# A change to a kernel

A Trainium2 kernel in Tile. Each change is traced through the code before it is run; then its result is given, and at the end why.

## The inputs

From the reference program:

~~~python
kernel_name = 'mk_perceiver_d2_seqx_r2_9e5c8c'
~~~

The reference program's inputs, by name, type and shape:

~~~text
x: float32 [8, 64, 512]
ctx_1024: float32 [8, 1601, 512]
mask_BxS2_bf1: bool [8, 1601]
L0_xattn_Wq: float32 [1024, 512]
L0_xattn_Wkv: float32 [2048, 512]
L0_xattn_Wout: float32 [512, 1024]
L0_xattn_b_out: float32 [512]
L0_attn_q_w: float32 [1024, 512]
L0_attn_k_w: float32 [256, 512]
L0_attn_v_w: float32 [256, 512]
L0_attn_o_w: float32 [512, 1024]
L0_attn_dw_r: float32 [512, 1, 7]
L0_attn_pw_r: float32 [512, 512]
L0_attn_dw_i: float32 [512, 1, 7]
L0_attn_pw_i: float32 [512, 512]
L0_attn_gate_w: float32 [512, 512]
L0_attn_alpha_raw: float32 [1]
L0_ffn_W_proj: float32 [512, 512]
L0_ffn_b_proj: float32 [512]
L0_ffn_W_gate: float32 [512, 8]
L0_ffn_W1: float32 [8, 512, 2048]
L0_ffn_b1: float32 [8, 2048]
L0_ffn_ln1_g: float32 [8, 2048]
L0_ffn_ln1_b: float32 [8, 2048]
L0_ffn_W2: float32 [8, 2048, 512]
L0_ffn_b2: float32 [8, 512]
L0_ffn_ln_g: float32 [512]
L0_ffn_ln_b: float32 [512]
L1_xattn_Wq: float32 [512, 512]
L1_xattn_bq: float32 [512]
L1_xattn_Wk: float32 [512, 512]
L1_xattn_bk: float32 [512]
L1_xattn_Wv: float32 [512, 512]
L1_xattn_bv: float32 [512]
L1_xattn_Wp: float32 [512, 512]
L1_xattn_bp: float32 [512]
L1_xattn_q_gamma: float32 [32]
L1_xattn_q_beta: float32 [32]
L1_xattn_k_gamma: float32 [32]
L1_xattn_k_beta: float32 [32]
L1_attn_Wq: float32 [512, 512]
L1_attn_Wk: float32 [512, 512]
L1_attn_Wv: float32 [512, 512]
L1_attn_u: float32 [16, 32]
L1_attn_v: float32 [16, 32]
L1_attn_Wo: float32 [512, 512]
L1_attn_bo: float32 [512]
L1_ffn_w1: float32 [2048, 512]
L1_ffn_b1: float32 [2048]
L1_ffn_w2: float32 [512, 2048]
L1_ffn_b2: float32 [512]
~~~

## The kernel

This version passes the check below. Parts that the changes do not touch are left out, as marked.

~~~python
from contextlib import ExitStack
import numpy as np
import concourse.bass as bass
import concourse.tile as tile
from concourse import mybir
from concourse.bass import ds, ts
from concourse.masks import make_identity
F32 = mybir.dt.float32
BF16 = mybir.dt.bfloat16
U8 = mybir.dt.uint8
U32 = mybir.dt.uint32
AF = mybir.ActivationFunctionType
ALU = mybir.AluOpType
AX = mybir.AxisListType
PSUM = bass.MemoryType.PSUM
DRAM = bass.MemoryType.DRAM
P = 128
B, S, D = 8, 64, 512
NT = B * S // P
DC = D // P
# ... lines 21 to 24 left out
FMAX = float(np.finfo(np.float32).max)
# ... lines 26 to 92 left out
NPAIR = LAST // 2
# ... lines 94 to 101 left out
def l0_xattn(K, x, d, ternary, kept):
    tc, nc = K.tc, K.nc
    with ExitStack() as es:
        wp = es.enter_context(tc.tile_pool(name="a_w", bufs=1))
        cp = es.enter_context(tc.tile_pool(name="a_ctx", bufs=NPAIR))
        dp = es.enter_context(tc.tile_pool(name="a_d", bufs=1, space=DRAM))
# ... lines 108 to 124 left out
        def load_columns(b, half=0):
            pairs = []
            for i in range(NPAIR):
                q = cp.tile([P, 7, QH], F32, tag="pair", name="ctxT")
# ... lines 129 to 138 left out
            if not half:
                for i, q in enumerate(pairs):
                    tc.keep_in_program_order(nc.sync.dma_start(kept[b][:, i], q))
            return pairs
        def load_rows(b):
            pairs = []
            for i in range(NPAIR):
                q = cp.tile([P, 7, QH], F32, tag="pair", name="ctx")
# ... lines 147 to 174 left out
                    ps = ps_m.tile([P, HALF], F32, tag="mm", name="vt_ps")
# ... lines 176 to 181 left out
                ps = ps_m.tile([P, QH], F32, tag="mm", name="vl_ps")
# ... lines 183 to 199 left out
            ps = ps_m.tile([P, HALF], F32, tag="mm", name="kl_ps")
# ... lines 201 to 210 left out
            ps = ps_m.tile([P, NG, B], F32, tag="mm", name="kkT_ps")
# ... lines 212 to 216 left out
            ps = ps_m.tile([P, NG, S], F32, tag="mm", name="row_ps")
# ... lines 218 to 254 left out
                ps = ps_m.tile([P, DC, P], F32, tag="mm", name="xt_ps")
# ... lines 256 to 270 left out
                ps = ps_m.tile([P, HALF], F32, tag="mm", name="q_ps")[:, :REST]
# ... lines 272 to 276 left out
                ps = ps_m.tile([P, HALF], F32, tag="mm", name="row_ps")[:, :REST]
# ... lines 278 to 281 left out
                    pair = [ps_m.tile([P, HALF], F32, tag="mm", name="qk_ps")[:, :REST] for _ in range(2)]
# ... lines 283 to 330 left out
                pair = [(ps_m.tile([P, DC, 2, S], F32, tag="mm", name="qk_ps") if j else bank([P, DC, 2, S], "qk_ps")) for _ in range(2)]
# ... lines 332 to 365 left out
        ps = ps_m.tile([P, B * NK], F32, tag="mm", name="m_ps")
# ... lines 367 to 379 left out
            ternary.scales(ps_m.tile([P, 16], F32, tag="mm", name="w_ps"), ones[:, 0:1])
# ... lines 381 to 470 left out
                ps = ps_m.tile([P, HALF], F32, tag="mm", name="s_ps")
# ... lines 472 to 518 left out
            ps = ps_m.tile([P, 4, P], F32, tag="mm", name="m_ps")
# ... lines 520 to 523 left out
            ps = ps_m.tile([P, HALF], F32, tag="mm", name="top_ps")
# ... lines 525 to 527 left out
        def softmax(s, top, tail):
            parts = []
            nc.vector.tensor_sub(tail[:TAIL], tail[:TAIL], top[:TAIL])
            nc.scalar.activation(tail[:TAIL], tail[:TAIL], AF.Exp)
            for k in range(0, LAST, 2):
                n = 2
                nc.vector.tensor_sub(s[:, k : k + n], s[:, k : k + n], top.unsqueeze(1).to_broadcast([P, n, HALF]))
                nc.scalar.activation(s[:, k : k + n], s[:, k : k + n], AF.Exp)
# ... lines 536 to 605 left out
            sums = ps_m.tile([P, NG // 2, S], F32, tag="mm", name="sum_ps")
# ... lines 607 to 610 left out
            ps = ps_m.tile([P, NG // 2, S], F32, tag="mm", name="v_ps")
# ... lines 612 to 627 left out
        def load_out():
            weights = []
            for k in range(0, NG, 3):
                w = cp.tile([P, 7, QH], F32, tag="pair", name="wo")[:, :6, :]
# ... lines 632 to 638 left out
            ps = ps_m.tile([P, D], F32, tag="mm", name="o_ps")
# ... lines 640 to 646 left out
        before = mixed = projection = None
# ... lines 648 to 678 left out
                finish()
                project()
                mixed = step - 1, attend(b0, half0, before, load_rows(b0))
            if step < 2 * B:
                before = softmax(s, top, tail)
            if step == 0:
                values_of_tails(left)
                keys_of_left(left, qT1)
            if step == 3:
                some(5 * NG)
                aside = of_weights()
        finish()
        project()
        for _ in aside:
            pass
NLOW = 4
NHIGH = 29
KS = 7
PADL = NHIGH + KS - 1
def fourier_constants():
    n = np.arange(S)
    f = np.arange(S // 2 + 1)
    ang = 2 * np.pi * ((f[:, None] * n[None, :]) % S) / S
    fwd = np.stack([np.cos(ang), -np.sin(ang)])
    w = np.where((f == 0) | (f == S // 2), 1.0, 2.0)[:, None] / S
    inv = np.stack([w * np.cos(ang), -w * np.sin(ang)])
    inv[1, 0] = inv[1, S // 2] = 0.0
    conv = np.zeros((2, S, 2, 2, PADL))
    ihigh = np.zeros((2, 2, 64, 2, S))
    mix = np.zeros((2, S, 2, S))
    spread = np.zeros((NT, 2, NT, 64))
    for b in range(2):
        at = slice(b * NHIGH, (b + 1) * NHIGH)
        for part in range(2):
            conv[b, :, part, b, KS - 1 :] = fwd[part, NLOW:].T
            ihigh[:, part, at, b, :] = inv[part, NLOW:]
            mix[b, :, b, :] += fwd[part, NLOW:].T @ inv[part, NLOW:]
        for t in range(NT):
            spread[t, b, t, at] = 1.0
    low = np.zeros((B, S, B, 2, NLOW))
    ilow = np.zeros((B, 2, NLOW, B, S))
    for b in range(B):
        for part in range(2):
            low[b, :, b, part] = fwd[part, :NLOW].T
            ilow[b, part, :, b] = inv[part, :NLOW]
    group = np.arange(64) // NLOW
    apart = np.where(group[:, None] == group[None, :], 0.0, -FMAX)
    f32 = {
        "c_conv": conv.reshape(P, 4 * PADL),
        "c_mix": mix.reshape(P, P),
        "c_ihigh": ihigh.transpose(0, 2, 1, 3, 4).reshape(P, 2 * P),
        "c_spread": spread.reshape(B, NT * 64),
        "c_low": low.reshape(NT, P, 64),
        "c_ilow": np.tile(ilow.reshape(64, B * S), (2, 1)),
        "c_twice": np.tile(np.eye(64), (2, 1)),
        "c_apart": np.concatenate([apart, apart]),
    }
    return {k: v.astype(np.float32) for k, v in f32.items()}
def l0_attn(K, x, d, after_loads, fold):
    tc, nc = K.tc, K.nc
    with ExitStack() as es:
        cp = es.enter_context(tc.tile_pool(name="b_c", bufs=1, side="right", reuse_waits="tile"))
        xp = es.enter_context(tc.tile_pool(name="b_x", bufs=1, side="right", reuse_waits="tile"))
        stp = es.enter_context(tc.tile_pool(name="b_st", bufs=2, side="right", reuse_waits="tile"))
        wp = es.enter_context(tc.tile_pool(name="b_w", bufs=1, reuse_waits="tile"))
        bp = es.enter_context(tc.tile_pool(name="b_b", bufs=1, reuse_waits="tile"))
        rp = es.enter_context(tc.tile_pool(name="b_r", bufs=2, reuse_waits="tile"))
        pm = es.enter_context(tc.tile_pool(name="b_ps", bufs=4, space=PSUM))
        ph = es.enter_context(tc.tile_pool(name="b_psh", bufs=4, space=PSUM))
        def weight(pool, name, shape, src):
            t = pool.tile(shape, F32, tag=name, name=name)
            nc.sync.dma_start(t, src)
            return t
        def const(name):
            a = d[name]
            return weight(cp, name, list(a.shape), a)
        def chunked(name):
            a = d[name]
            return weight(wp, name, [P, DC, a.shape[1]], a.rearrange("(c p) n -> p c n", p=P))
        low = weight(cp, "c_low", [P, NT, 64], d["c_low"].rearrange("t p n -> p t n"))
# ... lines 759 to 765 stand in the diff
        nc.sync.dma_start(raw, d["L0a_alpha"].unsqueeze(0).partition_broadcast(P))
        ow = weight(wp, "L0a_ow", [P, 4, 2, D], d["L0a_ow"].rearrange("c h p n -> p c h n"))
        pw = [chunked("L0a_pwrT"), chunked("L0a_pwiT")]
        mix, ilow = const("c_mix"), const("c_ilow")
        ihigh = weight(cp, "c_ihigh", [P, 2, P], d["c_ihigh"].rearrange("p (r n) -> p r n", r=2))
        xn = xp.tile([P, NT, D], F32, tag="xn", name="xn")
        K.layernorm(stp, x, xn)
        def half(i):
            return ds(64 * (i % 2), 64)
        after_loads(bp)
        xl = bp.tile([P, D], F32, tag="xl", name="xl")
        ps = pm.tile([P, D], F32, tag="mm", name="xl_ps")
        for t in range(NT):
            nc.tensor.matmul(ps[half(t)], lhsT=low[:, t, :], rhs=xn[:, t, :], start=t < 2, stop=t >= 2)
        nc.vector.tensor_copy(xl, ps)
        wide = [P, DC * 2 * NT * 2 * PADL]
        xc = bp.tile(wide, F32, tag="xc", name="xc").rearrange(
            "p (c r t b l) -> p c r t b l", c=DC, r=2, t=NT, b=2
        )
        def channels(c):
            for t in range(NT):
                ps = pm.tile([P, 2, 2, 2, PADL], F32, tag="mm", name="xc_ps")
                for i in range(2):
                    nc.tensor.matmul(
                        ps[:, i].rearrange("p r b l -> p (r b l)"),
                        lhsT=xn[:, t, ts(c + i, P)],
                        rhs=conv,
                        start=True,
                        stop=True,
                    )
                for i in range(2):
                    K.copy(xc[:, c + i, :, t], ps[:, i])
        channels(0)
        xlT = bp.tile([P, DC, 64], F32, tag="xlT", name="xlT")
        ps = pm.tile([P, DC, 64], F32, tag="mm", name="xlT_ps")
# ... lines 801 to 808 stand in the diff
        ps = pm.tile([P, D], F32, tag="mm", name="q_ps")
        for c in range(DC):
            for h in range(2):
                nc.tensor.matmul(
                    ps[half(h)], lhsT=xlT[:, c, :], rhs=qw[:, c, ts(h, D)], start=c == 0, stop=c == DC - 1
                )
        nc.scalar.mul(q, ps, 64**-0.5)
        channels(2)
        ps = pm.tile([P, 4, 2, 64], F32, tag="mm", name="qT_ps")
        for g in range(4):
            nc.tensor.transpose(ps[:, g].rearrange("p a n -> p (a n)"), q[:, ts(g, P)], K.ident)
        for h in range(2):
            r = half(h)
            nc.scalar.copy(
                qb[r, :, r].rearrange("p (a g) n -> p a g n", a=2), ps[r].rearrange("p g a n -> p a g n")
            )
        v = bp.tile([64, 256], F32, tag="v", name="v")
        k = bp.tile([P, 4, 2, 64], F32, tag="k", name="k")[64:]
        ps = pm.tile([P, 256], F32, tag="mm", name="kv_ps")
        for c in range(DC):
            for h, w in enumerate((vw, kw)):
                nc.tensor.matmul(ps[half(h)], lhsT=xlT[:, c, :], rhs=w[:, c, :], start=c == 0, stop=c == DC - 1)
        nc.vector.tensor_copy(
            k, ps[64:].rearrange("p (g n) -> p g n", n=64).unsqueeze(2).to_broadcast([64, 4, 2, 64])
        )
        nc.scalar.copy(v, ps[:64])
        kT = bp.tile([P, 4, 64], F32, tag="kT", name="kT")
        ps = pm.tile([P, 4, 64], F32, tag="mm", name="kT_ps")
        for g in range(4):
            nc.tensor.transpose(ps[:, g, :], k[:, g].rearrange("p a n -> p (a n)"), K.ident[64:, 64:])
        nc.vector.tensor_copy(kT, ps)
        s = bp.tile([P, NG, 64], F32, tag="s", name="s")
        ps = pm.tile([P, NG, 64], F32, tag="mm", name="s_ps")
        for g in range(NG):
# ... lines 843 to 857 stand in the diff
        nc.vector.tensor_scalar_mul(fused, xl, alpha[:, 1:2])
        p = pairs_attend(
            K, bp, pm, s, rs, [v[:, ds(64 * (g // 2), 64)] for g in range(NG)], 64, shared=True
        )
        pT = bp.tile([P, 4, P], F32, tag="pT", name="pT")
        ps = pm.tile([P, 4, P], F32, tag="mm", name="pT_ps")
        for i in range(4):
            nc.tensor.transpose(ps[:, i, :], p[:, ts(i, 2), :].rearrange("p g e -> p (g e)"), K.ident)
        nc.vector.tensor_copy(pT, ps)
        ps = pm.tile([P, D], F32, tag="mm", name="a_ps")
        for n in range(8):
            nc.tensor.matmul(
                ps[half(n)],
                lhsT=pT[:, n // 2, half(n)],
                rhs=ow[:, n // 2, n % 2, :],
                start=n < 2,
                stop=n >= 6,
            )
        nc.vector.scalar_tensor_tensor(fused, ps, alpha[:, 0:1], fused, ALU.mult, ALU.add)
        fold(pm, "mm")
        z = bp.tile([P, DC, 2, NT, 64], F32, tag="z", name="z")
        nc.gpsimd.memset(z.rearrange("p c r t n -> p (c r t) n")[:, :, 2 * NHIGH :], 0.0)
        hs = [[ph.tile([P, D], F32, tag="h", name="h_ps") for _ in range(2)] for _ in range(2)]
        for c in range(DC):
            for part in range(2):
                y = rp.tile([P, B, NHIGH], F32, tag="y", name="y", bufs=4)
                src = xc[:, c, part].rearrange("p t b l -> p (t b) l")
                for j in range(KS):
                    w = dw[:, c, part, j : j + 1]
                    if j == 0:
                        nc.scalar.mul(y, src[:, :, ds(j, NHIGH)], w)
                    else:
                        nc.vector.scalar_tensor_tensor(y, src[:, :, ds(j, NHIGH)], w, y, ALU.mult, ALU.add)
                nc.scalar.activation(
                    z[:, c, part, :, : 2 * NHIGH], y.rearrange("p (t b) l -> p t (b l)", b=2), AF.Gelu
                )
                for u in range(2):
                    nc.tensor.matmul(
                        hs[u][part],
                        lhsT=z[:, c, part, ts(u, 2), :].rearrange("p t n -> p (t n)"),
                        rhs=pw[part][:, c, :],
                        start=c == 0,
                        stop=c == DC - 1,
                    )
        a = bp.tile(wide, F32, tag="xc", name="a")[:, : 4 * D].rearrange("p (u r n) -> p u r n", u=2, r=2)
# ... lines 903 to 909 stand in the diff
            ys = [pm.tile([P, D], F32, tag="mm", name="y_ps") for _ in range(2)]
            for i in range(2):
                nc.tensor.matmul(ys[i], lhsT=ilow[:, ts(2 * u + i, P)], rhs=fused, start=True, stop=False)
            for i in range(2):
                nc.tensor.matmul(ys[i], lhsT=mix, rhs=xn[:, 2 * u + i, :], start=False, stop=False)
            for part in range(2):
                for i in range(2):
                    r = ds(64 * i, 64)
                    nc.tensor.matmul(
                        ys[i], lhsT=ihigh[r, part, :], rhs=a[r, u, part, :], start=False, stop=part == 1
                    )
            for i in range(2):
                nc.vector.tensor_add(x[:, 2 * u + i, :], x[:, 2 * u + i, :], ys[i])
def softmax_rows(K, pool, s):
    nc = K.nc
    shape = list(s.shape)
    m = pool.tile([P, NG], F32, tag="sm_m", name="sm_m")
    rs = pool.tile([P, NG], F32, tag="sm_rs", name="sm_rs")
    nc.vector.tensor_reduce(m, s, AX.X, ALU.max)
    nc.vector.tensor_sub(s, s, m.unsqueeze(2).to_broadcast(shape))
    nc.scalar.activation(s, s, AF.Exp)
    nc.vector.tensor_reduce(m, s, AX.X, ALU.add)
    nc.vector.reciprocal(rs, m)
    return rs
def pairs_attend(K, pool, psum, s, rs, vs, e, shared):
    nc = K.nc
    pT = pool.tile([64, NG, P], F32, tag="pa_pT", name="pa_pT")
    for g in range(0, NG, 4):
        ps = psum.tile([P, 4, P], F32, tag="mm", name="pa_t")
        for i in range(4):
            nc.tensor.transpose(ps[:64, i, :], s[:, g + i, :], K.ident)
        K.copy(pT[:, ds(g, 4), :], ps[:64])
    o = pool.tile([P, NG, e], F32, tag="pa_o", name="pa_o")
    ps = psum.tile([P, NG, 64], F32, tag="mm", name="pa_ps")
    for g in range(NG):
        nc.tensor.matmul(ps[:, g, :], lhsT=pT[:, g, :], rhs=vs[g], start=True, stop=True)
    own_heads(K, o, ps, rs, e, shared)
    return o
def own_heads(K, o, ps, rs, e, shared=False):
    if shared:
        K.nc.vector.tensor_mul(o, ps, rs.unsqueeze(2).to_broadcast([P, NG, e]))
        return
    for h in range(2):
        r = ds(64 * h, 64)
        K.nc.vector.tensor_mul(
            o[r], ps[r, :, ds(e * h, e)], rs[r].unsqueeze(2).to_broadcast([64, NG, e])
        )
E_ = 8
HID = 2048
CAP = 128
def routing_constants():
    i = np.arange(P)
    return {
        "c_before": (i[:, None] < i[None, :]).astype(np.float32),
        "c_slot": np.broadcast_to(i.astype(np.float32), (P, P)),
        "c_order": np.broadcast_to((E_ - np.arange(E_)).astype(np.float32), (P, NT, E_)),
    }
class Experts:
    MORE = 2
    def __init__(self, K, pool, d):
        self.K, self.pool, self.d = K, pool, d
        self.more = None
        self.held = {}
    def load_projection(self, gate):
        nc, d = self.K.nc, self.d
        self.wg, self.folded, self.bias = gate
        nc.sync.dma_start(self.wg, d["L0f_gate"].rearrange("(c p) n -> p c n", p=P))
        self.turned, self.wpj = (self.pool.tile([P, DC, 512], F32, tag="w2", name=n) for n in ("wpT", "wpj"))
        for t, name in (self.turned, "L0f_WpT"), (self.wpj, "L0f_Wp"):
            nc.sync.dma_start(t, d[name].rearrange("(c p) n -> p c n", p=P))
    def fold(self, psum, tag):
        nc = self.K.nc
        ps = psum.tile([P, 512], F32, tag=tag, name="gate_ps")
        for i in range(DC):
            for c in range(DC):
                nc.tensor.matmul(
                    ps[:, ts(i, E_)], lhsT=self.turned[:, c, ts(i, P)], rhs=self.wg[:, c, :E_],
                    start=c == 0, stop=c == DC - 1,
                )
        for c in range(DC):
            nc.tensor.matmul(
                ps[:E_, 64:65], lhsT=self.wg[:, c, :E_], rhs=self.wg[:, c, E_:], start=c == 0, stop=c == DC - 1
            )
        nc.vector.tensor_copy(self.folded.rearrange("p c e -> p (c e)"), ps[:, : DC * E_])
        nc.vector.tensor_scalar_mul(self.bias, self.K.ident[:E_, :E_], ps[:E_, 64:65])
    def place(self, i, tag):
        pool = self.pool if self.more is None or i % (4 + self.MORE) < 4 else self.more
        return pool.tile([P, DC, 512], F32, tag=tag, name=tag)
    def load(self, e):
        if e >= E_:
            return
        nc, d = self.K.nc, self.d
        w1, w2 = [], []
        for n in range(4):
            t = self.place(4 * e + n, "w1")
            nc.sync.dma_start(t, d["L0f_W1"][e, :, ts(n, 512)].rearrange("(c p) n -> p c n", p=P))
            w1.append(t)
        for n in range(4):
            t = self.pool.tile([P, DC, 512], F32, tag="w2", name="w2")
            nc.sync.dma_start(t, d["L0f_W2"][e, ts(n, 512), :].rearrange("(c p) n -> p c n", p=P))
            w2.append(t)
        self.held[e] = w1, w2
def l0_ffn(K, x, d, experts, slots, done, ahead):
    tc, nc = K.tc, K.nc
    with ExitStack() as es:
        wp = es.enter_context(tc.tile_pool(name="c_w", bufs=1, reuse_waits="tile"))
        bp = es.enter_context(tc.tile_pool(name="c_b", bufs=1, reuse_waits="tile"))
        lp = es.enter_context(tc.tile_pool(name="c_l", bufs=2, reuse_waits="tile"))
        experts.more = es.enter_context(tc.tile_pool(name="c_m", bufs=experts.MORE, reuse_waits="tile"))
        ph = es.enter_context(tc.tile_pool(name="c_psh", bufs=4, space=PSUM, reuse_waits="tile"))
        pt = es.enter_context(tc.tile_pool(name="c_pst", bufs=2, space=PSUM, reuse_waits="tile"))
        pm = es.enter_context(tc.tile_pool(name="c_psm", bufs=2, space=PSUM, reuse_waits="tile"))
# ... lines 1022 to 1026 left out
        before = weight("c_before", [P, P], d["c_before"])
# ... lines 1028 to 1035 left out
        xf = bp.tile([P, NT, D], F32, tag="xf", name="xf")
        key = bp.tile([P, NT], F32, tag="key", name="key")
        index = bp.tile([P, NT], U32, tag="index", name="index")
        op = es.enter_context(tc.tile_pool(name="c_o", bufs=1, reuse_waits="tile"))
        chosen = [op.tile([P, NT, P], F32, tag=f"chosen{e}", name="chosen") for e in range(2)]
        with tc.tile_pool(name="c_q", bufs=1, reuse_waits="tile") as qp:
# ... lines 1042 to 1058 left out
            one = qp.tile([P, NT, E_], F32, tag="one", name="one")
# ... lines 1060 to 1065 left out
            earlier = qp.tile([P, NT, E_], F32, tag="earlier", name="earlier")
# ... lines 1067 to 1086 left out
            for t in range(NT):
                ps = pm.tile([P, D], F32, tag="mm", name="xf_ps")
# ... lines 1089 to 1102 left out
        def gather(e):
# ... lines 1104 to 1108 left out
            ps = pm.tile([P, DC, CAP], F32, tag="mm", name="tok_ps")
# ... lines 1110 to 1126 left out
        class Hidden:
# ... lines 1128 to 1158 left out
            def out(self):
                ps = pm.tile([P, D], F32, tag="mm", name="oe_ps")
# ... lines 1161 to 1169 left out
        after = gather(1)
# ... lines 1171 to 1192 left out
        o = bp.tile([P, NT, D], F32, tag="xf", name="o")
# ... lines 1194 to 1215 left out
        self.K, self.d, self.pool, self.queries = K, d, keys, queries
# ... lines 1217 to 1238 left out
        self.sums = [self.pool.tile([P, 4 * P], F32, tag=f"sums{i}", name="sums") for i in range(2)]
# ... lines 1240 to 1258 left out
GROUPS = NPAIR // PAIRS
# ... lines 1260 to 1262 left out
        self.before = None
# ... lines 1264 to 1280 left out
        self.before = mul, take, x_, p5
# ... lines 1282 to 1291 left out
        self.before = None
# ... lines 1293 to 1295 left out
def l1_xattn(K, x, d, ahead, queries_done, in_last, kept):
    tc, nc = K.tc, K.nc
    SET = 2 * P
    with ExitStack() as es:
        dp = es.enter_context(tc.tile_pool(name="d_d", bufs=1, space=DRAM))
        ep = es.enter_context(tc.tile_pool(name="d_e", bufs=1, reuse_waits="tile"))
        cp = es.enter_context(tc.tile_pool(name="d_c", bufs=GROUPS, reuse_waits="tile"))
# ... lines 1303 to 1315 left out
        def load(b, g):
            q = cp.tile([P, PAIRS, 7, QH], F32, tag="ctxT", name="ctxT")
# ... lines 1318 to 1334 left out
        ones, minus_half, sums = ahead.ones, ahead.minus_half, ahead.sums
# ... lines 1336 to 1340 left out
        spread = dp.tile([B, P, DC, S], F32, tag="spread", name="spread")
        ps = bank([P, DC], "bk_ps")
        nc.tensor.matmul(ps, lhsT=ahead.across, rhs=bk, start=True, stop=True)
# ... lines 1344 to 1444 left out
        with tc.tile_pool(name="d_q", bufs=1, reuse_waits="tile") as tq, tc.tile_pool(name="d_l", bufs=2, reuse_waits="tile") as lp:
# ... lines 1446 to 1490 left out
            for t in range(NT):
# ... lines 1492 to 1510 left out
                nc.sync.dma_start(spread[ds(2 * t, 2)].rearrange("b p c q -> p c b q"), qs)
# ... lines 1512 to 1517 left out
        def queries_of(b, c):
            for i in range(4):
                r = ds(DH * i, DH)
                nc.sync.dma_start(qb[c][r, i, :], spread[b, r, c, :])
        def scores(c, r, spare=False):
            if spare:
                s = cp.tile([P, PAIRS, 7, QH], F32, tag="ctxT", name="s").rearrange("p u k (h q) -> p (u k) h q", q=S)
# ... lines 1525 to 1557 left out
        def exponentials(s, m=None):
# ... lines 1559 to 1568 left out
            for k0, n in (0, 7), (7, NK - 7):
                part = s[:, ds(k0, n)]
                nc.vector.tensor_sub(part, part, top.to_broadcast([P, n, 2 * P]))
                nc.scalar.activation(part, part, AF.Exp)
# ... lines 1573 to 1579 left out
        def attend(c, s, total, acc, rs):
            for k in range(NK):
                for j in range(2):
# ... lines 1583 to 1589 left out
                    if k == j == 0:
                        tc.keep_in_program_order(product)
# ... lines 1592 to 1699 left out
    of = np.arange(P) // DH % 2
# ... lines 1701 to 1704 left out
class TernaryWeights:
# ... lines 1706 to 1720 left out
    def pass_by(self, piece, i):
        w = piece([D], "wraw").rearrange("p a b -> p (a b)")
        self.tc.keep_in_program_order(self.nc.scalar.dma_start(self.shaped(w, i), self.from_[i]))
# ... lines 1724 to 1726 left out
    def measure(self, w, i):
        self.tc.keep_in_program_order(
# ... lines 1729 to 1738 left out
    def round(self, w, i):
        nc, n = self.nc, i // 8
        q = w.bitcast(BF16)[:, :1024]
        keep = self.tc.keep_in_program_order
# ... lines 1743 to 1754 left out
def rms_levels(K, pool, y, top, mean_square, scale=1.0, eps=None):
# ... lines 1756 to 1767 left out
def l1_tail(K, x, d, w, known):
    tc, nc = K.tc, K.nc
    FIRST = NT - 1
    with ExitStack() as es:
        def early_pool(name):
            return es.enter_context(tc.tile_pool(name=name, bufs=1, reuse_waits="tile"))
# ... lines 1774 to 1777 left out
        dp = es.enter_context(tc.tile_pool(name="e_d", bufs=1, space=DRAM))
        pe = es.enter_context(tc.tile_pool(name="e_pse", bufs=3, space=PSUM))
        pm = es.enter_context(tc.tile_pool(name="e_psm", bufs=3, space=PSUM))
# ... lines 1781 to 1909 left out
        def probabilities(t):
            p = ring("j", "p")
            qu = groups[t // FIRST].qu[:, :, t % FIRST]
            halves = of_pairs(pm, "mm", qu, lambda r, c, b: kT[r, c, ds((2 * t + b) * S, S)], "s_ps")
# ... lines 1914 to 1920 left out
            nc.scalar.activation(rows, rows, AF.Exp)
# ... lines 1922 to 1925 left out
        def turn(p):
            pT = ring("j", "pT").rearrange("p j c b k -> p j c (b k)")
            for j in range(2):
                ps = pm.tile([P, D], F32, tag="mm", name="pT_ps")
# ... lines 1930 to 1933 left out
        def attend(t, pT):
            o = [
                pm.tile([P, D], F32, tag="mm", name="o_ps").rearrange("p (c h q) -> p c h q", c=DC, h=2)
# ... lines 1937 to 1956 left out
        def out(t, oT):
            ps = pm.tile([P, D], F32, tag="mm", name="out_ps")
# ... lines 1959 to 2013 left out
        def layer2(t, h, level):
# ... lines 2015 to 2017 left out
            ps = pm.tile([P, D], F32, tag="mm", name="o2_ps")
# ... lines 2019 to 2025 left out
        keys(first, pm, "mm")
        p = probabilities(0)
        last.turn()
        values(first, pm, "mm")
# ... lines 2030 to 2049 left out
def program(tc, d):
    nc = tc.nc
    with tc.tile_pool(name="const", bufs=1) as cp, tc.tile_pool(name="memory", bufs=1, space=DRAM) as memory:
        K = Ctx(tc, cp)
        x = cp.tile([P, NT, D], F32, tag="x", name="x")
        nc.sync.dma_start(x[:, 0, :], d["x"][:P])
        w = TernaryWeights(K, cp, memory, d)
# ... lines 2057 to 2059 left out
        with tc.tile_pool(name="experts", bufs=4) as ep, tc.tile_pool(name="gate", bufs=1, reuse_waits="tile") as gp:
# ... lines 2061 to 2076 left out
            ahead = Ahead(
                K, d,
                keys.enter_context(tc.tile_pool(name="keys", bufs=1, side="right")),
                queries.enter_context(tc.tile_pool(name="queries", bufs=1, side="right")),
# ... lines 2081 to 2083 left out
        with tc.tile_pool(name="early", bufs=NT - 1) as sp:
# ... lines 2085 to 2175 left out
~~~

## The check

Each version is built for the chip and then run in the instruction-level simulator with its race detector on. The run must end, and the outputs must be finite and agree with the reference within bounds. A version can fail by a data race, a semaphore race, a deadlock, NaN or inf, wrong values, a read of memory that it has not written, or a refusal by the build. The simulator fills memory that was never written with NaN and refuses most reads of bytes that still belong to an earlier tile. Tile gives a tile its slot at its first write; tiles of one tag take their slots in the order in which the code first writes them, while other ready work may be reordered; a deadlock over slots is found when the kernel is built.

## Change 1, to the kernel above

~~~diff
--- before.py
+++ after.py
@@ -759,7 +759,10 @@
         conv, twice = const("c_conv"), const("c_twice")
         dw = weight(cp, "L0a_dw", [P, DC, 2, KS], d["L0a_dw"])
         qw, kw, vw = chunked("L0a_qwT"), chunked("L0a_kwT"), chunked("L0a_vwT")
-        apart, spread = const("c_apart"), const("c_spread")
+        apart = const("c_apart")
+        spread = cp.tile([P, NT * 64], F32, tag="c_spread", name="c_spread")
+        for i in range(4):
+            nc.sync.dma_start(spread[ds(32 * i, B)], d["c_spread"])
         gw = chunked("L0a_gwT")
         alpha = cp.tile([P, 2], F32, tag="alpha", name="alpha")
         raw = cp.tile([P, 1], F32, tag="alpha_raw", name="alpha_raw")
@@ -801,8 +804,9 @@
         for c in range(DC):
             nc.tensor.matmul(ps[:, c, :], lhsT=xl[:, ts(c, P)], rhs=twice, start=True, stop=True)
         nc.vector.tensor_copy(xlT, ps)
-        mT = bp.tile([P, DC, B], F32, tag="mT", name="mT")
-        nc.vector.tensor_scalar_mul(mT, xlT.rearrange("p c (b k) -> p c b k", b=B)[:, :, :, 0], 1.0 / S)
+        mT = bp.tile([P, DC, 32], F32, tag="mT", name="mT")
+        nc.gpsimd.memset(mT, 0.0)
+        nc.vector.tensor_scalar_mul(mT[:, :, :B], xlT.rearrange("p c (b k) -> p c b k", b=B)[:, :, :, 0], 1.0 / S)
         qb = bp.tile([P, NG, P], F32, tag="qb", name="qb")
         nc.gpsimd.memset(qb, 0.0)
         q = bp.tile([P, D], F32, tag="q", name="q")
@@ -843,15 +847,14 @@
             nc.tensor.matmul(ps[:, g, :], lhsT=qb[:, g, :], rhs=kT[:, g // 2, :], start=True, stop=True)
         nc.vector.tensor_add(s, ps, apart.unsqueeze(1).to_broadcast([P, NG, 64]))
         rs = softmax_rows(K, rp, s)
-        gates = bp.tile([B, D], F32, tag="gates", name="gates")
-        ps = pm.tile([P, D], F32, tag="mm", name="g_ps")
+        gates = bp.tile([P, P], F32, tag="gates", name="gates")
+        ps = pm.tile([P, P], F32, tag="mm", name="g_ps")
         for c in range(DC):
             for i in range(4):
                 nc.tensor.matmul(
-                    ps[ds(32 * i, B), :P], lhsT=mT[:, c, :], rhs=gw[:, c, ts(i, P)], start=c == 0, stop=c == DC - 1
+                    ps[ds(32 * i, 32)], lhsT=mT[:, c, :], rhs=gw[:, c, ts(i, P)], start=c == 0, stop=c == DC - 1
                 )
-        for i in range(4):
-            nc.scalar.activation(gates[:, ts(i, P)], ps[ds(32 * i, B), :P], AF.Sigmoid)
+        nc.scalar.activation(gates, ps, AF.Sigmoid)
         nc.scalar.activation(alpha[:, 0:1], raw, AF.Sigmoid)
         nc.vector.tensor_scalar(alpha[:, 1:2], alpha[:, 0:1], -1.0, 1.0, ALU.mult, ALU.add)
         fused = bp.tile([P, D], F32, tag="fused", name="fused")
@@ -903,7 +906,9 @@
         for u in range(2):
             gate = rp.tile([P, D], F32, tag="gate", name="gate")
             ps = pm.tile([P, D], F32, tag="mm", name="gate_ps")
-            nc.tensor.matmul(ps, lhsT=spread[:, ts(u, P)], rhs=gates, start=True, stop=True)
+            for i in range(4):
+                r = ds(32 * i, B)
+                nc.tensor.matmul(ps[:, ts(i, P)], lhsT=spread[r, ts(u, P)], rhs=gates[r], start=True, stop=True)
             nc.scalar.copy(gate, ps)
             for part in range(2):
                 nc.vector.tensor_mul(a[:, u, part, :], hs[u][part], gate)
~~~

### Trace

1. The diff, hunk by hunk.
- Hunk 1: `spread` goes from `const("c_spread")`, shape [8, 256], to a [128, 256] tile in `cp`, tag `c_spread`. Four `nc.sync` DMAs write partitions 0-7, 32-39, 64-71 and 96-103.
- Hunk 2: `mT` (`bp`) grows from [128, 4, 8] to [128, 4, 32], with a GpSimd memset first and a VectorE write of columns 0-7.
- Hunk 3: `gates` goes from [8, 512] to [128, 128] and `g_ps` from [128, 512] to [128, 128]. The matmul outputs cover 32 partitions instead of 8, and one Sigmoid replaces four.
- Hunk 4: one matmul into `gate_ps` (`pm`, tag `mm`) becomes four. Operands start at partitions 0, 32, 64 and 96, and outputs are column blocks `ts(i, P)` of the one tile.

2. `spread` loads. `spread.reshape(B, NT * 64)` with NT = 8·64/128 = 4 gives [8, 256], from 4·2·4·64 = 2048 elements. Each destination `spread[ds(32 * i, B)]` is [8, 256], so the shapes match. The four destinations are disjoint partition ranges, and source and destination are both fp32, so no cast is asked of the sync queue. Are unwritten partitions read? The only printed reader is `lhsT=spread[r, ts(u, P)]` with `r = ds(32 * i, B)`, exactly the loaded rows. Columns 0-127 (u=0) and 128-255 (u=1) lie inside 256. The per-partition size stays 1 KiB.

3. `mT`. `nc.gpsimd.memset(mT, 0.0)` covers 4·32 fp32 = 512 B per partition in SBUF, which is legal for GpSimd. `tensor_scalar_mul(mT[:, :, :B], ...)` then overwrites columns 0-7 from an input of shape [128, 4, 8]. Both write the same tile, and Tile orders the write after the write. The next GpSimd instruction is `memset(qb, 0.0)` on a different tile, which reads nothing. The reader `lhsT=mT[:, c, :]` takes 32 columns: 8 hold values and 24 hold zeros, so all are written.

4. `g_ps` accumulation. Each matmul has lhsT [128, 32], rhs `gw[:, c, ts(i, P)]` [128, 128] and output [32, 128] at partition 32i.
- c=0: i=0..3 all carry `start=True`.
- c=1, 2: accumulate.
- c=3: stop.

Do four open groups in one bank clear each other's bits? The Trainium skill, "PSUM — Partial Sum Buffer", states that a first matmul clears the bits of the bank only in the quadrants it writes. Group i writes quadrant i alone, so the groups are independent. All operands start at partition 0 with K=128, so these are column tiles, which may share a bank on disjoint partitions. All 128×128 elements are now written, so `activation(gates, ps, AF.Sigmoid)` reads no unwritten PSUM. Padded rows give sigmoid(0) = 0.5, which is finite and never read later.

5. Values of `gates`. Old layout: `gates[b, 128i + n]` = sigmoid of `ps[32i + b, n]`. New layout: `gates[32i + b, n]` holds the same number. Old product: `gate[m, 128i + n]` = Σ_b `spread[b, 128u + m]`·`gates[b, 128i + n]`. New product for block i: Σ_b `spread[32i + b, 128u + m]`·`gates[32i + b, n]`, written to `ps[:, ts(i, P)]`. Every copy of `spread` is the same array, so the two products agree. Lines 844-857 are in the diff, and the only printed reader of `gates` is this matmul.

6. Written-bits in `gate_ps`. Each of the four matmuls has `start=True, stop=True`. A later start clears bits but not data, and nothing accumulates afterwards. The four blocks of 128 columns cover all 512 columns before `nc.scalar.copy(gate, ps)`. On values alone this hunk is correct.

7. Operand legality in hunk 4. For i = 0..3, lhsT and rhs both start at partition 32i with K = 8, and the output starts at partition 0 with M = 128. The Trainium skill, "TensorE: Matmul & The Clock Gate", gives the tile row as the start partition of lhsT and rhs, at 0, 32, 64 or 96. All four starts are allowed and the two operands agree. The tile positions are therefore (0,0), (32,0), (64,0) and (96,0): four different row tiles.

8. Bank of those writes. `gate_ps` is [128, 512] fp32 = 2048 B per partition, exactly one bank.
- i=0 writes bytes 0-511.
- i=1 writes bytes 512-1023.
- i=2 writes bytes 1024-1535.
- i=3 writes bytes 1536-2047.

Each write covers all four quadrants. Does anything separate them? They are consecutive TensorE instructions with no other engine's work between. Matmuls start and end in program order, but matmuls in distinct row groups run concurrently and start a few ns apart, so program order does not keep them from overlapping. The Trainium skill, "PSUM — Partial Sum Buffer", states that different row tiles may not access one bank at the same time and that software must synchronise them. It also states that two such writes in one tiling mode into one bank × quadrant raise the collision at 4 or more fp32 columns. Here there are 128 columns each, all in the same 32-row mode. Tile gives two TensorE instructions queue order only, which does not suffice across row tiles. The diff adds no wait and no separate PSUM tile per row tile. The pair i=0, i=1 at u=0 is an unordered conflict on one bank, and it repeats for each neighbouring pair and again at u=1.

9. Contrast in the unchanged code. The row-tiled matmuls `lhsT=ihigh[r, part, :]` with `r = ds(64 * i, 64)` write `ys[i]`, two live tiles of tag `mm` and hence two banks. The old `gate_ps` matmul was a single instruction at row 0. The new loop is the printed place where several row tiles share a tile back to back.

10. Slots and space. The number of `mm` allocations is unchanged, and `g_ps` is still padded to one bank, so the slot order in `pm` (bufs=4) is the same. In SBUF, `gates` drops from 2048 B to 512 B and `mT` rises from 128 B to 512 B per partition, a net fall. The three removed Sigmoids take with them only waits on `g_ps`, and the remaining Sigmoid depends on all sixteen matmuls through the whole-tile read.

11. Weighing. Hunks 1 to 3 close on written bytes, shapes, accumulation and values. Hunk 4 is numerically right, but it issues four row-tile matmuls into the single bank of `gate_ps` with only queue order between them. That holds on every schedule, because no semaphore separates them. No earlier fault was found. The printed lines do not show whether the builder would refuse this pattern before simulation. The forecast is a PSUM bank conflict at the second matmul of the `gate_ps` loop for u=0.

Verdict before the run: it fails with a data race (chance of passing: 14 in 100).

### Result

The version failed with a data race.

~~~text
PsumBankConflict: PSUM bank conflict (core 0): PE WRITE(gate_ps_9658) and the earlier PE WRITE(gate_ps_9658) both use PSUM bank 0, partitions 0-31, and nothing orders them: the earlier instruction is PE instruction #4067 and engine PE is only synchronized with PE instructions through #4030. PSUM collision: two Tensor Engine matmuls from different row tiles (stationary operands at SBUF partitions 0 and 32, tiling mode 32x128) write the same PSUM bank quadrant (partitions 0-127 and 0-127) without ordering. The PE array runs different row tiles of one tiling mode concurrently; on trn2 this is NRT error 1004 (PSUM_COLLISION) at 4 or more fp32 columns per matmul and silently wrong sums at 1-2 columns.
Prior Instruction I-9659 :  PE Matmult out=[dt.float32@gate_ps_9658_set:[[512, 128], [1, 128]]] in=[dt.float32@gates_9475_set:[[128, 8], [1, 128]], dt.float32@c_spread_9271_set:[[256, 8], [1, 128]]] start_tensor_calc=True stop_tensor_calc=True tile_size=(32, 128) tile_position=(0, 0) 
Current Instruction I-9660 :  PE Matmult out=[dt.float32@gate_ps_9658_set+128:[[512, 128], [1, 128]]] in=[dt.float32@gates_9475_set+4096:[[128, 8], [1, 128]], dt.float32@c_spread_9271_set+8192:[[256, 8], [1, 128]]] start_tensor_calc=True stop_tensor_calc=True tile_size=(32, 128) tile_position=(32, 0) 
~~~

## Trying a fix

Step 8 found this: I-9659, tile position (0, 0), and I-9660, position (32, 0) at offset +128, are its i=0 and i=1 writes into one `gate_ps`. PE #4067 lies beyond the synchronized #4030. Each row tile needs its own PSUM tile.

~~~diff
--- before.py
+++ after.py
@@ -906,9 +906,9 @@
         for u in range(2):
             gate = rp.tile([P, D], F32, tag="gate", name="gate")
-            ps = pm.tile([P, D], F32, tag="mm", name="gate_ps")
             for i in range(4):
                 r = ds(32 * i, B)
-                nc.tensor.matmul(ps[:, ts(i, P)], lhsT=spread[r, ts(u, P)], rhs=gates[r], start=True, stop=True)
-            nc.scalar.copy(gate, ps)
+                ps = pm.tile([P, P], F32, tag="mm", name="gate_ps")
+                nc.tensor.matmul(ps, lhsT=spread[r, ts(u, P)], rhs=gates[r], start=True, stop=True)
+                nc.scalar.copy(gate[:, ts(i, P)], ps)
             for part in range(2):
                 nc.vector.tensor_mul(a[:, u, part, :], hs[u][part], gate)
~~~

Four live tiles of tag `mm` lie in four banks, and a reused slot waits for the ScalarE copy, which waits for its matmul. The copies fill all 512 columns of `gate`. The new risk is slot pressure: six `mm` tiles per u instead of three in `pm` with bufs=4. Each gate tile is freed by its own copy, and `ys` of u=0 needs nothing from u=1, so no cycle over slots is expected. Chance of passing: 90 in 100.

The patched version passed the check.

The pass confirms that a separate tile for each row tile closes the conflict, and that six `mm` tiles per u fit bufs=4 without deadlock; the patched version was not run on a chip. It cures the fault and keeps hunks 1 to 3 and the four row-tiled products of hunk 4, giving up the single copy into `gate` and passing six `mm` tiles per u, instead of three, through the same four slots. No second printed place needs mending: `g_ps` holds column tiles, and the `ihigh` products write two separate tiles.

## Why change 1 failed

The rule is the one that step 8 takes from the page on PSUM: different row tiles may not use one bank at the same time, and software must synchronise them. Disjoint columns do not help. Before the change, one matmul at row 0 wrote all of `gate_ps`.

A chip would be harmed too: by that page, 128 columns per matmul is in the range that raises error 1004 (not run).

The trace in hindsight. Steps 7 and 8 decided it, and they hold. The result settles the doubt in step 11: the build accepted the pattern and the simulator reported it. It also confirms step 8's 32-row mode for K = 8. The patched version keeps the operands of steps 2 to 5 and the products of step 5, and its pass agrees with them. Step 6's four starts in one bank are no longer exercised, since each product now has its own tile. The trace named no second fault, and the patched run showed none.

To carry over. When one matmul is split into several whose `lhsT` and `rhs` start at different partitions (0, 32, 64, 96), check whether their outputs fall in the same PSUM bank and quadrant. Column slices of one PSUM tile that fits a bank share that bank, and TensorE queue order does not separate row tiles of one tiling mode; another bank, or a wait for the earlier matmul, does.
